# A change to a kernel

A Trainium2 kernel in raw Bass. Each change is traced through the code before it is run; then its result is given, and at the end why.

## The inputs

The reference program's inputs, by name, type and shape:

~~~text
x: float32 [8, 112, 256]
ctx_512: float32 [8, 375, 128]
L0_attn_Wih_q: float32 [1024, 256]
L0_attn_Whh_q: float32 [1024, 256]
L0_attn_b_q: float32 [1024]
L0_attn_Wih_k: float32 [1024, 256]
L0_attn_Whh_k: float32 [1024, 256]
L0_attn_b_k: float32 [1024]
L0_attn_Wq1: float32 [64, 256]
L0_attn_bq1: float32 [64]
L0_attn_Wq2: float32 [1024, 64]
L0_attn_bq2: float32 [1024]
L0_attn_Wk1: float32 [64, 256]
L0_attn_bk1: float32 [64]
L0_attn_Wk2: float32 [256, 64]
L0_attn_bk2: float32 [256]
L0_attn_Wv: float32 [256, 256]
L0_attn_bv: float32 [256]
L0_attn_Wo: float32 [256, 1024]
L0_xattn_Wq: float32 [256, 256]
L0_xattn_bq: float32 [256]
L0_xattn_Wk: float32 [128, 256]
L0_xattn_bk: float32 [256]
L0_xattn_Wv: float32 [128, 256]
L0_xattn_bv: float32 [256]
L0_ffn_w_gate: int32 [768, 256]
L0_ffn_w_up: int32 [768, 256]
L0_ffn_w_down: int32 [256, 768]
L1_attn_Wq: float32 [256, 256]
L1_attn_bq: float32 [256]
L1_attn_Wk: float32 [256, 256]
L1_attn_bk: float32 [256]
L1_attn_Wv: float32 [256, 256]
L1_attn_bv: float32 [256]
L1_attn_Wo: float32 [256, 256]
L1_attn_bo: float32 [256]
L1_xattn_Wq: float32 [256, 256]
L1_xattn_bq: float32 [256]
L1_xattn_Wk: float32 [128, 256]
L1_xattn_bk: float32 [256]
L1_xattn_Wv: float32 [128, 256]
L1_xattn_bv: float32 [256]
L1_xattn_Wo: float32 [256, 256]
L1_xattn_bo: float32 [256]
L1_ffn_gate_w: float32 [9, 256]
L1_ffn_dyn_gate_w: float32 [8, 128, 256]
L1_ffn_dyn_up_w: float32 [8, 128, 256]
L1_ffn_dyn_down_w: float32 [8, 256, 128]
L1_ffn_sh_gate_w: float32 [1, 512, 256]
L1_ffn_sh_up_w: float32 [1, 512, 256]
L1_ffn_sh_down_w: float32 [1, 256, 512]
L2_attn_Wq: float32 [256, 1024]
L2_attn_Wk: float32 [256, 512]
L2_attn_Wv: float32 [256, 512]
L2_attn_Wo: float32 [1024, 256]
L2_xattn_ln1_g: float32 [256]
L2_xattn_ln1_b: float32 [256]
L2_xattn_ln2_g: float32 [256]
L2_xattn_ln2_b: float32 [256]
L2_xattn_a1_wq: float32 [16, 256, 32]
L2_xattn_a1_wk: float32 [16, 256, 32]
L2_xattn_a1_wv: float32 [16, 256, 32]
L2_xattn_a1_li1_w: float32 [512, 256]
L2_xattn_a1_li1_b: float32 [256]
L2_xattn_a1_lnx_g: float32 [256]
L2_xattn_a1_lnx_b: float32 [256]
L2_xattn_a1_lny_g: float32 [256]
L2_xattn_a1_lny_b: float32 [256]
L2_xattn_a1_ln3_g: float32 [256]
L2_xattn_a1_ln3_b: float32 [256]
L2_xattn_a1_li2_w: float32 [256, 1024]
L2_xattn_a1_li2_b: float32 [1024]
L2_xattn_a1_li3_w: float32 [1024, 256]
L2_xattn_a1_li3_b: float32 [256]
L2_xattn_a2_wq: float32 [16, 256, 32]
L2_xattn_a2_wk: float32 [16, 128, 32]
L2_xattn_a2_wv: float32 [16, 128, 32]
L2_xattn_a2_li1_w: float32 [512, 256]
L2_xattn_a2_li1_b: float32 [256]
L2_xattn_a2_lnx_g: float32 [256]
L2_xattn_a2_lnx_b: float32 [256]
L2_xattn_a2_lny_g: float32 [128]
L2_xattn_a2_lny_b: float32 [128]
L2_xattn_a2_ln3_g: float32 [256]
L2_xattn_a2_ln3_b: float32 [256]
L2_xattn_a2_li2_w: float32 [256, 1024]
L2_xattn_a2_li2_b: float32 [1024]
L2_xattn_a2_li3_w: float32 [1024, 256]
L2_xattn_a2_li3_b: float32 [256]
L2_ffn_w1_w: float32 [1024, 256]
L2_ffn_w1_s: float32 [1024]
L2_ffn_w2_w: float32 [1024, 256]
L2_ffn_w2_s: float32 [1024]
L2_ffn_h1_w: float32 [1024, 1024]
L2_ffn_h1_s: float32 [1024]
L2_ffn_h2_w: float32 [1024, 1024]
L2_ffn_h2_s: float32 [1024]
L2_ffn_w3_w: float32 [256, 1024]
L2_ffn_w3_s: float32 [256]
L3_attn_Wp: float32 [256, 40]
L3_attn_bp: float32 [40]
L3_attn_Wv: float32 [256, 256]
L3_attn_Wo: float32 [256, 256]
L3_xattn_Wq: float32 [256, 256]
L3_xattn_Wkv: float32 [512, 128]
L3_xattn_Wo: float32 [256, 256]
L3_ffn_gate_w: float32 [1024, 256]
L3_ffn_up_w: float32 [1024, 256]
L3_ffn_down_w: float32 [256, 1024]
L3_ffn_s_in: float32 [1]
L3_ffn_s_in_down: float32 [1]
~~~

## The kernel

This version passes the check below. Parts that the changes do not touch are left out, as marked.

~~~python
import numpy as np
import concourse.bass as bass
import concourse.mybir as mybir
from concourse.alu_op_type import AluOpType as ALU
F32 = mybir.dt.float32
BF16 = mybir.dt.bfloat16
I32 = mybir.dt.int32
ACT = mybir.ActivationFunctionType
AX = mybir.AxisListType.X
P = 128
B, S, D = 8, 112, 256
T = B * S
# ... lines 13 to 16 left out
HALF = B // 2
# ... lines 18 to 25 left out
    def up(self):
        self.sent += self.step
        return self.sem, self.step
# ... lines 29 to 86 left out
        self.gates_full = new("gates_full")
        self.gates_sum = new("gates_sum")
        self.gates_in = new("gates_in")
        self.act_sig = new("act_sig")
        self.act_tanh = new("act_tanh")
        self.cell_ready = new("cell_ready")
        self.tc_ready = new("tc_ready")
        self.h_parts = new("h_parts")
# ... lines 95 to 117 left out
        self.h_mid = new("h_mid")
        self.xw_in = new("xw_in")
        self.whh_scaled = new("whh_scaled")
# ... lines 121 to 133 left out
        self.mem, self.start, self.at, self.end = mem, start, start, start + words
# ... lines 135 to 159 left out
class Core:
    def __init__(self, nc, stack, ins, layouts, out):
        self.nc, self.stack, self.ins, self.layouts, self.out = nc, stack, ins, layouts, out
# ... lines 163 to 165 left out
        mem = stack.enter_context(nc.sbuf_tensor("memory", [P, words], F32))
        ps = stack.enter_context(nc.psum_tensor("banks", [P, 8, 512], F32))
        self.mem, self.banks = mem, ps
        self.bank = lambda n, parts=P, cols=512: ps[0:parts, n, 0:cols]
# ... lines 170 to 176 left out
        self.A = Region(mem, whole.at, 22528)
# ... lines 178 to 188 left out
        self.at = {}
        self.ring, self.ring_at = (), 0
    def load(self, pack, region):
        landed = Signal(self.nc, self.stack, f"{pack}_landed", 16)
        self.landed[pack] = landed
        first, arrays = region.at, {}
# ... lines 195 to 208 left out
        self.at[key] = n
# ... lines 210 to 242 left out
    SP, PE, A, V, G = nc.sync, nc.tensor, nc.scalar, nc.vector, nc.gpsimd
# ... lines 244 to 246 left out
    k.ident, k.causal, k.upper, k.spread = c["ident"], c["causal"], c["upper"], c["spread"]
# ... lines 248 to 254 left out
def norm_half_dve(k, half, src, xn, xT, before):
    nc, s, V, st = k.nc, k.s, k.nc.vector, k.stats4
# ... lines 257 to 267 left out
    for j in range(HALF):
        V.tensor_scalar(xn[:, j, :], src[:, half * HALF + j, :], st[:, j, 6:7], st[:, j, 9:10],
                        ALU.subtract, ALU.mult).then_inc(*s.xn_ready.up())
# ... lines 271 to 275 left out
    s, G, st = k.s, k.nc.gpsimd, k.stats4
# ... lines 277 to 280 left out
    s, PE = k.s, k.nc.tensor
# ... lines 282 to 290 left out
class Attention:
# ... lines 292 to 304 left out
        self.G = self.H // self.Q
# ... lines 306 to 321 left out
    def order(self):
# ... lines 323 to 325 left out
        for b in range(B):
            pieces = [(kind, b - 1, i) for kind, i in self.epilogue if b > 0]
            pieces += [(kind, b + 1, i) for kind, i in self.prologue if b + 1 < B]
            slots = Slots(pieces, self.gaps)
# ... lines 330 to 345 left out
    def scoring(self, b, g, slots):
        for h in range(self.Q):
            yield "scores", b, self.Q * g + h
            if slots and h < self.Q - 1 and (self.wide or h == self.Q // 2 - 1):
                yield from slots.next()
# ... lines 351 to 355 left out
        s, PE = self.s, self.nc.tensor
# ... lines 357 to 376 left out
    def pe(self):
        k, s, PE = self.k, self.s, self.nc.tensor
        H, Q, G, C, nk, hd = self.H, self.Q, self.G, self.C, self.nk, self.hd
        k.ring, k.ring_at = self.ring, 0
        self.pe_begin()
        for step, b, i in self.order():
# ... lines 383 to 485 left out
    def act(self):
        k, s, A = self.k, self.s, self.nc.scalar
        H, Q, G, C, nk = self.H, self.Q, self.G, self.C, self.nk
        self.act_begin()
        for step, b, i in self.order():
            u = self.bufs[b % 2]
            if step == "scores" and self.wide:
# ... lines 493 to 496 left out
                A.activation(self.P_both[gi % 2][:, n % Q, :], k.bank((b * H + n) % 3, S, nk), ACT.Exp,
                             bias=u["nmax"][:, n:n + 1], scale=1.0,
                             accum_out=u["total"][:, n:n + 1]).then_inc(*s.exp_done.up())
            elif step == "weigh":
# ... lines 501 to 508 left out
                for h in range(Q):
                    A.activation(P_sb[:, h, :], src[:, h, :], ACT.Exp, bias=u["nmax"][:, n + h:n + h + 1], scale=1.0,
                                 accum_out=u["total"][:, n + h:n + h + 1]).then_inc(*s.exp_done.up())
            elif step == "turn" and i[1] == 1:
# ... lines 513 to 517 left out
                A.copy(self.PT_both[gi % 2][0:rows, c, :], k.bank(4 + c, rows, Q * S)).then_inc(*s.pt_a.up())
            elif step == "k":
# ... lines 520 to 522 left out
                if self.k_bias is None:
                    A.copy(kT[:, t0:t0 + n, :], bk.rearrange("p (t n) -> p t n", t=n)).then_inc(*s.k_ready.up())
                else:
                    for t in range(n):
                        ins = A.activation(kT[:, t0 + t, :], bk[:, t * nk:(t + 1) * nk], ACT.Identity,
                                           bias=self.k_bias[:, t0 + t:t0 + t + 1], scale=1.0)
# ... lines 529 to 533 left out
    def dve(self):
        k, s, nc, V = self.k, self.s, self.nc, self.nc.vector
        H, Q, G, C, nk, hd = self.H, self.Q, self.G, self.C, self.nk, self.hd
        self.dve_begin()
        for step, b, i in self.order():
            u = self.bufs[b % 2]
            if step == "scores" and self.wide:
                n = i
                V.wait_ge(*s.sc_full(b * H + n + 1))
                V.tensor_reduce(u["nmax"][:, n:n + 1], k.bank((b * H + n) % 3, S, nk), AX, ALU.max,
                                negate=True).then_inc(*s.nmax_ready.up())
            elif step == "weigh":
# ... lines 546 to 558 left out
                V.tensor_reduce(u["nmax"][:, n:n + Q], src, AX, ALU.max, negate=True).then_inc(*s.nmax_ready.up())
# ... lines 560 to 573 left out
            elif step == "values" and self.spread:
# ... lines 575 to 578 left out
                own = k.bank(7, S, 512).rearrange("p (h x) -> p h x", x=hd)
                if Q * (Q + 1) <= 512 // hd:
                    V.tensor_copy(o[:, Q * g * hd:Q * (g + 1) * hd].rearrange("p (h d) -> p h d", h=Q),
                                  own[:, 0:Q * (Q + 1):Q + 1, :]).then_inc(*s.own_ready.up())
                else:
                    for h in range(Q):
                        ins = V.tensor_copy(o[:, (Q * g + h) * hd:(Q * g + h + 1) * hd], own[:, Q * h + h, :])
# ... lines 586 to 644 left out
    def dve_query(self, b, u, ps):
        s, V = self.s, self.nc.vector
# ... lines 647 to 649 left out
        if self.q_bias is None:
            V.tensor_scalar(q, ps, self.scale, None, ALU.mult).then_inc(*s.q_ready.up())
        else:
            V.scalar_tensor_tensor(out=q, in0=ps, scalar=self.scale,
# ... lines 654 to 656 left out
        s, V = self.s, self.nc.vector
# ... lines 658 to 662 left out
        s, V, x = self.s, self.nc.vector, self.k.x[:, b, :]
# ... lines 664 to 670 left out
        s, V, st = self.s, self.nc.vector, self.k.stats
# ... lines 672 to 677 left out
    def dve_norm(self, src, dst):
        s, V, st = self.s, self.nc.vector, self.k.stats
        V.wait_ge(*s.rstd_ready(s.stat_ready.count()))
        return V.tensor_scalar(dst, src, st[:, 6:7], st[:, 9:10], ALU.subtract, ALU.mult)
    def dve_turned(self, pt):
        self.nc.vector.tensor_copy(self.xT, pt).then_inc(*self.s.xT_ready.up())
    def pool(self):
        k, s, G = self.k, self.s, self.nc.gpsimd
        self.pool_begin()
        norms = 0
        for step, b, i in self.order():
# ... lines 689 to 706 left out
class Tiled(Attention):
# ... lines 708 to 721 left out
    def order(self):
# ... lines 723 to 730 left out
        for at, (b, g) in enumerate(groups):
# ... lines 732 to 760 left out
        k, s, PE = self.k, self.s, self.nc.tensor
# ... lines 762 to 815 left out
    def act_weigh(self, u, b, i, r):
        gi, n = 4 * b + i, self.head(i, r)
        self.nc.scalar.activation(self.P_both[gi % 2][:, r, :], self.k.bank(r, S, CK), ACT.Exp,
                                  bias=u["nmax"][:, 4 * i + r:4 * i + r + 1], scale=1.0,
                                  accum_out=u["total"][:, n:n + 1]).then_inc(*self.s.exp_done.up())
    def act_more(self, step, b, i, u):
        k, s, A = self.k, self.s, self.nc.scalar
# ... lines 823 to 833 left out
        elif step == "turn4" and i[1] == 0:
# ... lines 835 to 838 left out
            A.copy(self.PT_both[gi % 2][0:CR, c, :],
                   k.bank(k.at["turn", gi, c], CR, 4 * S)).then_inc(*s.pt_a.up())
        elif step == "inverse":
# ... lines 842 to 844 left out
            A.copy(self.R.rearrange("p t s -> p (t s)"),
# ... lines 846 to 848 left out
    def dve_more(self, step, b, i, u):
        k, s, V = self.k, self.s, self.nc.vector
        if step == "four":
            for h in range(2):
                V.wait_ge(*s.sc_full(2 * (4 * b + i) + h + 1))
                V.tensor_reduce(u["nmax"][:, 4 * i + 2 * h:4 * i + 2 * h + 2], k.banks[0:S, 2 * h:2 * h + 2, 0:CK], AX,
# ... lines 855 to 882 left out
        s, G = self.s, self.nc.gpsimd
# ... lines 884 to 894 left out
    def dve_parity(self):
        k, s, V = self.k, self.s, self.nc.vector
        V.tensor_reduce(self.parity, k.rows16.rearrange("p (r m) -> p m r", m=2), AX, ALU.add).then_inc(*s.vstep.up())
        V.wait_ge(*s.vstep.now())
        V.tensor_scalar(self.parity, self.parity, self.scale, None, ALU.mult).then_inc(*s.vstep.up())
# ... lines 900 to 910 left out
        s, V = self.s, self.nc.vector
# ... lines 912 to 922 left out
        s, V = self.s, self.nc.vector
# ... lines 924 to 934 left out
        s, V = self.s, self.nc.vector
# ... lines 936 to 945 left out
class TiledSelf(Tiled):
# ... lines 947 to 959 left out
    def order(self):
# ... lines 961 to 988 left out
        k, s, PE = self.k, self.s, self.nc.tensor
# ... lines 990 to 1026 left out
    def act_more(self, step, b, i, u):
        k, s, A = self.k, self.s, self.nc.scalar
        if step == "inverse":
            pass
        elif step == "weights":
# ... lines 1032 to 1034 left out
            for g in range(4):
                n = self.head(g, i)
                A.activation(self.P_all[:, i, g, :], k.bank(i, S, 4 * S)[:, g * S:(g + 1) * S], ACT.Exp,
                             bias=u["nmax"][:, 4 * i + g:4 * i + g + 1], scale=1.0,
                             accum_out=u["total"][:, n:n + 1]).then_inc(*s.exp_done.up())
        elif step == "turned":
            if i:
# ... lines 1042 to 1044 left out
                A.copy(self.PT_all[:, i, :], k.bank(4 + i % 2, S, 4 * S)).then_inc(*s.pt_a.up())
        else:
            super().act_more(step, b, i, u)
    def dve_more(self, step, b, i, u):
        k, s, V = self.k, self.s, self.nc.vector
        if step == "all":
            V.wait_ge(*s.sc_full(b + 1))
            for r in range(4):
                V.tensor_reduce(u["nmax"][:, 4 * r:4 * r + 4], k.bank(r, S, 4 * S).rearrange("p (g n) -> p g n", g=4), AX,
# ... lines 1054 to 1075 left out
        s, G = self.s, self.nc.gpsimd
# ... lines 1077 to 1083 left out
class Recurrence:
    GT = 8
    def __init__(self, k):
        self.k, self.nc, self.s = k, k.nc, k.s
        GT = self.GT
        self.w = k.load("l0a", k.A)
        k.after_pack = k.A.at
        self.whh = k.A.take(3, 2, KD, GT * P, dt=BF16)
        self.raw = k.load("l0a_whh", k.A)["whh"]
        self.bias = k.load("l0a_bias", k.biases)
        self.xW = Region(k.mem, k.Bm.start, 15360).take(2, S, GT * B)
        wk = k.work.rest()
        self.hs = wk.take(2, KD, B, S)
        self.xn = wk.take(HALF, D, parts=S)
        self.sums = wk.take(2, GT * B)
        self.gates = wk.take(2, 5, KD * B)
        self.prod = wk.take(2, 2, KD * B)
        self.tc = wk.take(2, KD * B)
        self.h = wk.take(2, 3, KD * B)
        self.upper = [self.h[:, l].rearrange("p s c -> p (s c)").bitcast(BF16).rearrange(
            "p (s c two) -> p s c two", s=3, two=2)[:, :, :, 1] for l in range(2)]
        flat = k.banks.rearrange("p n c -> p (n c)")
        self.slots = [flat[:, 1024 * l + 320:1024 * l + 576].rearrange("p (s c) -> p s c", s=4) for l in range(2)]
    def run(self):
        self.dve()
        self.pe()
        self.act()
        self.pool()
        self.k.close_stage()
    def pe(self):
        k, s, PE, GT, w, whh = self.k, self.s, self.nc.tensor, self.GT, self.w, self.whh
        for half in range(2):
            norm_half_pe(k, self.xn, half)
        PE.wait_ge(*k.landed["l0a"].now())
# ... lines 1118 to 1128 left out
        for t in range(S):
            for l in range(2):
                for part in (2, 1, 0):
                    if part == 2:
                        PE.wait_ge(*s.h_hi(max(2 * t + l, 1)))
                    elif part == 1 and t:
                        PE.wait_ge(*s.h_mid(2 * t + l - 1))
                    elif part == 0 and t:
                        PE.wait_ge(*s.h_parts(2 * t + l - 1))
                    for g in range(GT):
                        for j in range(KD):
                            ins = self.nc.tensor.matmul(
# ... lines 1141 to 1154 stand in the diff
            A.wait_ge(*s.whh_g(2 * l + 1))
            A.copy(self.whh[:, 1, l], self.raw[:, l]).then_inc(*s.whh_a.up())
        A.wait_ge(*s.gates_sum(4 * self.GT))
        for l in range(2):
# ... lines 1159 to 1167 stand in the diff
                A.activation(self.tc[:, l], self.gates[:, l, 0], ACT.Tanh, scale=0.5).then_inc(*s.tc_ready.up())
    def act_input(self, t, l):
        self.nc.scalar.copy(self.slots[l][:, 3, :], self.xW[:, l, t, :]).then_inc(*self.s.xw_in.up())
    def pool(self):
        k, s, G = self.k, self.s, self.nc.gpsimd
        for half in range(2):
            norm_half_pool(k, half)
        G.wait_ge(*k.landed["l0a_whh"].now())
        for l in range(2):
            G.wait_ge(*s.whh_a(2 * l + 1))
            G.tensor_tensor(self.raw[:, l], self.raw[:, l], self.whh[:, 0, l], ALU.subtract).then_inc(*s.whh_g.up())
            G.wait_ge(*s.whh_a(2 * l + 2))
            G.wait_ge(*s.whh_g(2 * l + 1))
# ... lines 1181 to 1186 stand in the diff
    def dve(self):
        k, s, V, GT = self.k, self.s, self.nc.vector, self.GT
        for half in range(2):
            norm_half_dve(k, half, k.x, self.xn, k.xnT[:, :, half * HALF:(half + 1) * HALF, :], half)
        V.wait_ge(*k.landed["l0a_bias"].now())
        for half in range(2):
            for n in range(2 * GT):
                l, g = divmod(n, GT)
                at = 2 * GT * half + n
# ... lines 1196 to 1246 stand in the diff
        self.k, self.nc, self.s = k, k.nc, k.s
        self.ring = (2, 3, 4, 5)
    def take_units(self, take):
        k = self.k
        self.P = [take(2, 4, S, parts=S) for _ in range(2)]
        self.PT = take(2, 4, S, parts=S)
        rows = Region(k.mem, k.small.at, 96)
        self.nmax, self.total, self.inv = ([rows.take(8, parts=S) for _ in range(2)] for _ in range(3))
    def pe(self):
        k, s, PE = self.k, self.s, self.nc.tensor
        k.ring, k.ring_at = self.ring, 0
        self.pe_begin()
        for step, b, i in self.order():
# ... lines 1260 to 1283 left out
    def act(self):
        k, s, A = self.k, self.s, self.nc.scalar
        for step, b, i in self.order():
            n = self.units * b + i
            if step == "exp":
                for h in range(2):
# ... lines 1290 to 1292 left out
                    for j in range(4):
                        at, weights = 4 * h + j, self.P[n % 2][:, h, j, :]
                        A.activation(weights, weights, ACT.Exp,
                                     bias=self.nmax[n % 2][:, at:at + 1], scale=1.0,
# ... lines 1297 to 1299 left out
    def dve(self):
        k, s, V = self.k, self.s, self.nc.vector
        self.dve_begin()
        for step, b, i in self.order():
            n = self.units * b + i
            if step == "max":
# ... lines 1306 to 1312 left out
                for h in range(2):
                    V.wait_ge(*s.masked(2 * n + h + 1))
                    V.tensor_reduce(self.nmax[n % 2][:, 4 * h:4 * h + 4], self.P[n % 2][:, h], AX, ALU.max,
# ... lines 1316 to 1327 left out
    def copy_turned(self, copy, n, h):
        k = self.k
        return copy(self.PT[:, h].rearrange("p j s -> p (j s)"), k.bank(k.at["turn", n, h], S, 4 * S))
    def pool(self):
        k, s, G = self.k, self.s, self.nc.gpsimd
        for step, b, i in self.order():
# ... lines 1334 to 1344 left out
class L0Attn(Causal):
# ... lines 1346 to 1350 left out
    def __init__(self, k, lstm):
        super().__init__(k)
        self.w, self.bias, self.hs = lstm.w, lstm.bias, lstm.hs
# ... lines 1354 to 1359 left out
    def order(self):
# ... lines 1361 to 1371 left out
        k, s, PE, w = self.k, self.s, self.nc.tensor, self.w
# ... lines 1373 to 1407 left out
    def act_more(self, step, b, i):
        k, s, A = self.k, self.s, self.nc.scalar
        if step == "values":
# ... lines 1411 to 1414 left out
            A.copy(self.oT[b % 2][:, 4 * i:4 * i + 4, :].rearrange("p t s -> p (t s)"),
                   k.bank(6 + n % 2, P, 4 * S)).then_inc(*s.oT_ready.up())
    def dve_begin(self):
        s, V = self.s, self.nc.vector
        V.tensor_scalar(self.bq2s, self.bias["bq2"], 0.125, None, ALU.mult).then_inc(*s.vstep.up())
        V.wait_ge(*s.vstep.now())
    def dve_more(self, step, b, i):
        k, s, V = self.k, self.s, self.nc.vector
        if step == "hid":
# ... lines 1424 to 1426 left out
            V.tensor_scalar(self.r1[:, i, :], k.bank(k.at["hid", b, i], 64, S),
                            self.bias[("bq1", "bk1")[i]][0:64, :], 0.0, ALU.add, ALU.max).then_inc(*s.hid_ready.up())
# ... lines 1429 to 1436 left out
        elif step == "keys":
# ... lines 1438 to 1440 left out
            V.tensor_tensor(self.kT[b % 2], k.bank(k.at["keys", b], P, 4 * S).rearrange("p (t s) -> p t s", t=4),
                            self.bias["bk2"].unsqueeze(2).broadcast_to([P, 4, S]), ALU.add).then_inc(*s.k_ready.up())
        elif step == "v":
# ... lines 1444 to 1446 left out
            V.tensor_tensor(self.v[b % 3], k.bank(k.at["v", b], S, D), self.bias["bv"][0:S, :],
# ... lines 1448 to 1455 left out
class CrossL0(Attention):
    H, nk, hd = 1, CK, D
    scale, qm, k_pieces = 1.0, None, KD
# ... lines 1459 to 1488 left out
        s, PE = self.s, self.nc.tensor
# ... lines 1490 to 1496 left out
        s, V, x = self.s, self.nc.vector, self.k.x[:, b, :]
# ... lines 1498 to 1500 left out
class Cross(Tiled):
    hd = 16
    scale, k_pieces, qm = 0.25, KD, None
# ... lines 1504 to 1534 left out
        k, s, V = self.k, self.s, self.nc.vector
# ... lines 1536 to 1542 left out
class L1Attn(TiledSelf):
    hd = 16
    scale, k_pieces, key_step, share, near, qm = 0.25, 1, 2, 0.6, True, None
# ... lines 1546 to 1569 left out
        k, s, PE = self.k, self.s, self.nc.tensor
# ... lines 1571 to 1580 left out
    def act_more(self, step, b, i, u):
        k, s, A = self.k, self.s, self.nc.scalar
        if step == "near":
            A.wait_ge(*s.near_full(b + 1))
            A.copy(u["near"].rearrange("p t s -> p (t s)"),
# ... lines 1586 to 1589 left out
        s, G = self.s, self.nc.gpsimd
# ... lines 1591 to 1596 left out
class L2Attn(Causal):
# ... lines 1598 to 1611 left out
    def order(self):
# ... lines 1613 to 1629 left out
        k, s, PE = self.k, self.s, self.nc.tensor
# ... lines 1631 to 1661 left out
    def act_more(self, step, b, i):
        k, s, A = self.k, self.s, self.nc.scalar
        if step == "turn":
            for h in range(2):
# ... lines 1666 to 1668 left out
                self.copy_turned(A.copy, b, h).then_inc(*s.pt_ready.up())
        elif step == "values":
            for h in range(2):
# ... lines 1672 to 1674 left out
                A.copy(self.oT[b % 2][:, 4 * h:4 * h + 4, :].rearrange("p t s -> p (t s)"),
                       k.bank(6 + h, P, 4 * S)).then_inc(*s.oT_ready.up())
        elif step == "v":
# ... lines 1678 to 1680 left out
            A.copy(self.v[b % 3], k.bank(k.at["v", b], S, self.KV * P)).then_inc(*s.v_ready.up())
        elif step == "xT":
# ... lines 1683 to 1685 left out
            A.copy(self.xT[b % 2].rearrange("p j s -> p (j s)"),
                   k.bank(k.at["xT", b], P, KD * S)).then_inc(*s.xT_ready.up())
    def dve_more(self, step, b, i):
        k, s, V, rope, tmp = self.k, self.s, self.nc.vector, self.rope, self.tmp
# ... lines 1690 to 1711 left out
        k, s, G = self.k, self.s, self.nc.gpsimd
# ... lines 1713 to 1720 left out
class L2Block(Attention):
    H, hd = 16, 32
    scale, qm = float(np.float32(32) ** np.float32(-0.5)), None
# ... lines 1724 to 1740 left out
        k, s, PE = self.k, self.s, self.nc.tensor
# ... lines 1742 to 1756 left out
        s, V = self.s, self.nc.vector
# ... lines 1758 to 1763 left out
        V = self.nc.vector
# ... lines 1765 to 1769 left out
        k, s, V = self.k, self.s, self.nc.vector
# ... lines 1771 to 1786 left out
    def act_more(self, step, b, i, u):
        k, s, A = self.k, self.s, self.nc.scalar
        if step == "v" and i in self.v_by_act:
            rows, F = self.chunks[i][1], self.w_v.shape[2]
            A.wait_ge(*s.v_full(self.C * b + i + 1))
            A.copy(u["v"][0:rows, i, :], k.bank(k.at["v", b, i], rows, F)).then_inc(*s.v_ready.up())
# ... lines 1793 to 1798 left out
        s, G = self.s, self.nc.gpsimd
# ... lines 1800 to 1812 left out
class L2Block1(L2Block, TiledSelf):
# ... lines 1814 to 1820 left out
    def __init__(self, k):
        self.keep = k.upper
# ... lines 1823 to 1841 left out
class L2Block2(L2Block, Tiled):
# ... lines 1843 to 1852 left out
    def __init__(self, k):
        super().__init__(k)
        take = buffers(Region(k.mem, k.after_acc, k.work.end - k.after_acc), k.a_hi, Region(k.mem, k.Bm.start, 8192))
# ... lines 1856 to 1879 left out
        k, s, PE = self.k, self.s, self.nc.tensor
# ... lines 1881 to 1889 left out
        k, s, V, cst, ctx = self.k, self.s, self.nc.vector, self.cst, self.ctx
# ... lines 1891 to 1908 left out
    def pool_more(self, step, b, i, u):
        s, G, cst = self.s, self.nc.gpsimd, self.cst
# ... lines 1911 to 1914 left out
        elif step == "cn":
# ... lines 1916 to 1918 left out
            for c in range(CC):
                ins = G.tensor_scalar(self.cn[0:CR, c, :], self.ctx[0:CR, c, :], cst[0:CR, c, 6:7], cst[0:CR, c, 9:10],
                                      ALU.subtract, ALU.mult)
# ... lines 1922 to 1924 left out
class L3Attn(Attention):
# ... lines 1926 to 1942 left out
    def order(self):
# ... lines 1944 to 1947 left out
    def pe(self):
        k, s, PE, w = self.k, self.s, self.nc.tensor, self.w
        k.ring, k.ring_at = self.ring, 0
        PE.wait_ge(*k.landed["l3a"].now())
        for step, b in self.order():
# ... lines 1953 to 1969 left out
            elif step == "feats":
                PE.wait_ge(*s.feat_ready(b + 1))
                bank = k.next_bank(("feats", b), s.q_ready(b + 1))
                flat = self.feat[i].rearrange("p h f -> p (h f)")
                for t in range(KD):
                    ins = k.tp(k.bank(bank, P, KD * S)[:, t * S:(t + 1) * S], flat[:, t * P:(t + 1) * P])
# ... lines 1976 to 2008 left out
    def act(self):
        k, s, A = self.k, self.s, self.nc.scalar
        A.wait_ge(*k.landed["l3a"].now())
        for step, b in self.order():
# ... lines 2013 to 2019 left out
            elif step == "paths":
# ... lines 2021 to 2023 left out
                A.activation(self.t[i].rearrange("p e h -> p (e h)"), k.bank(k.at["paths", b], S, self.H * DEPTH),
                             ACT.Tanh, bias=0.0, scale=0.5).then_inc(*s.path_ready.up())
            elif step == "feats":
# ... lines 2027 to 2031 left out
                A.activation(self.q[i].rearrange("p t s -> p (t s)"), bk, ACT.Copy, bias=0.0,
                             scale=self.w["coef"][:, 0:1]).then_inc(*s.q_ready.up())
            elif step == "scores":
# ... lines 2035 to 2037 left out
                A.activation(self.PT[i].rearrange("p r t s -> p r (t s)"), k.banks[0:S, 0:4, 0:KD * S], ACT.Exp,
                             bias=0.0, scale=1.0).then_inc(*s.exp_done.up())
    def dve(self):
        k, s, V = self.k, self.s, self.nc.vector
# ... lines 2042 to 2074 left out
        k, s, G = self.k, self.s, self.nc.gpsimd
# ... lines 2076 to 2100 left out
class Gated:
# ... lines 2102 to 2104 left out
    def gated_pe(self, i, xT, wg, wu):
        k, s, PE, n = self.k, self.s, self.nc.tensor, self.tiles
        flat = [xT[:, j].rearrange("p b s -> p (b s)") for j in range(KD)]
# ... lines 2108 to 2114 left out
    def gated_act(self, i, scale=None):
        k, s, A, n = self.k, self.s, self.nc.scalar, self.tiles
        for t in range(n):
# ... lines 2118 to 2123 left out
            else:
                A.activation(self.g_sb[:, t % 2, :], k.bank(bk, P, HT), ACT.Silu,
                             scale=scale[:, t:t + 1]).then_inc(*s.silu_ready.up())
    def gated_dve(self, i, h, scale=None):
        k, s, V, n = self.k, self.s, self.nc.vector, self.tiles
        for t in range(n):
            bk, at = self.HALF_BANKS[t % 3], n * i + t
            V.wait_ge(*s.silu_ready(at + 1))
            if scale is None:
                V.tensor_tensor(h[:, t, :], self.g_sb[:, t % 2, :], k.bank(bk + 1, P, HT),
                                ALU.mult).then_inc(*s.h_ready.up())
            else:
                V.scalar_tensor_tensor(out=h[:, t, :], in0=k.bank(bk + 1, P, HT), scalar=scale[:, t:t + 1],
# ... lines 2137 to 2140 left out
        at = HALF * i + j
# ... lines 2142 to 2144 left out
class L0Ffn(Gated):
# ... lines 2146 to 2162 left out
        s, PE = self.s, self.nc.tensor
# ... lines 2164 to 2171 left out
    def act(self):
        s, A = self.s, self.nc.scalar
        A.wait_ge(*self.k.landed["l0f"].now())
        A.activation(self.w["wg"], self.wi["wg"], ACT.Copy, scale=1.0 / 127.0)
        A.activation(self.w["wu"], self.wi["wu"], ACT.Copy, scale=1.0 / 127.0).then_inc(*s.whh_a.up())
# ... lines 2177 to 2179 left out
        k, s, V = self.k, self.s, self.nc.vector
# ... lines 2181 to 2190 left out
        s, G = self.s, self.nc.gpsimd
# ... lines 2192 to 2196 left out
class Chain:
    def __init__(self, k):
        self.s, self.V, self.A = k.s, k.nc.vector, k.nc.scalar
# ... lines 2200 to 2208 left out
    def copy(self, out, a):
        self.V.wait_ge(*self.s.vstep.now())
        self.V.tensor_copy(out, a).then_inc(*self.s.vstep.up())
    def red(self, out, a, op):
        self.V.wait_ge(*self.s.vstep.now())
        self.V.tensor_reduce(out, a, AX, op).then_inc(*self.s.vstep.up())
# ... lines 2215 to 2221 left out
class L1Ffn:
# ... lines 2223 to 2246 left out
        k, s, PE, E = self.k, self.s, self.nc.tensor, self.E
# ... lines 2248 to 2258 left out
        k, s, V, E = self.k, self.s, self.nc.vector, self.E
# ... lines 2260 to 2263 left out
    def route(self):
        k, s, nc, V, PE, E, take = self.k, self.s, self.nc, self.nc.vector, self.nc.tensor, self.E, self.take
# ... lines 2266 to 2270 left out
        size, prob, cum, a1, first, total = e3(), e1(), e1(), e1(), e1(), e1()
        turn = k.turn8[0:S, :].unsqueeze(1).broadcast_to([S, B, E])
        V.wait_ge(*s.route_out(2))
        c.copy(rest, sc)
# ... lines 2275 to 2277 left out
        for r in range(TOP):
            c.red(a1, rest, ALU.max)
            if r == 0:
                c.copy(first, a1)
                c.tt(t1, sc, wide(first), ALU.subtract)
# ... lines 2283 to 2293 left out
            c.tt(t2, wide(a1), sc, ALU.subtract)
            c.tt(t2, t2, t1, ALU.is_le)
            c.tt(t3, rest, wide(a1), ALU.subtract)
# ... lines 2297 to 2305 left out
            if r < TOP - 1:
                c.ts(t1, pick, MASKED, None, ALU.mult)
                c.tt(rest, rest, t1, ALU.add)
                c.tt(a1, a1, first, ALU.subtract)
# ... lines 2310 to 2313 left out
                else:
                    c.copy(cum, a1)
# ... lines 2316 to 2319 left out
        flat = t1.rearrange("p b e -> p (b e)")
        PE.wait_ge(*s.vstep.now())
        k.fill(2, s.rows_ready(1))
        PE.matmul(k.bank(2, S, B * E), k.prefix[0:S, :], flat, start=True, stop=True)
        k.fill(3, s.rows_ready(1))
        PE.matmul(k.bank(3, S, B * E), k.ones[0:S, 0:S], flat, start=True, stop=True).then_inc(*s.count_full.up())
# ... lines 2326 to 2337 left out
        c.copy(weight[:, :, E:E + 1], logits[:, :, E:E + 1])
        c.red(a1, weight, ALU.max)
        w9 = lambda a: a.unsqueeze(2).broadcast_to([S, B, E + 1])
        c.tt(weight, weight, w9(a1), ALU.subtract)
# ... lines 2342 to 2349 left out
    def experts_pe(self):
        k, s, PE, E, w, h = self.k, self.s, self.nc.tensor, self.E, self.w, self.h
# ... lines 2352 to 2354 left out
        for i in range(2):
            flat = [k.xnT[:, j, i * HALF:(i + 1) * HALF, :].rearrange("p b s -> p (b s)") for j in range(KD)]
            for u in range(U + 1):
                if u < U:
                    wg, wu, c = (w["dg"], w["du"], u) if u < E else (w["sg"], w["su"], u - E)
                    bk = (0, 2, 4)[u % 3]
                    for o, ww in ((0, wg), (1, wu)):
                        k.fill(bk + o, s.h_ready(U * i + u + 1))
                        ins = k.project(k.bank(bk + o, P, HT), [ww[:, j, c * P:(c + 1) * P] for j in range(KD)], flat)
# ... lines 2364 to 2375 left out
        k, s, A, U = self.k, self.s, self.nc.scalar, self.E + 4
# ... lines 2377 to 2383 left out
        k, s, V, E, U = self.k, self.s, self.nc.vector, self.E, self.E + 4
# ... lines 2385 to 2406 left out
class GeluBlock:
# ... lines 2408 to 2417 left out
    def pe(self):
        k, s, PE = self.k, self.s, self.nc.tensor
        for i in range(2):
            flat = [k.xnT[:, j, i * HALF:(i + 1) * HALF, :].rearrange("p b s -> p (b s)") for j in range(KD)]
            for t in range(8):
                k.fill(t % 4, s.h_ready(8 * i + t + 1))
                k.project(k.bank(t % 4, P, HT), [self.w2[:, j, t * P:(t + 1) * P] for j in range(KD)],
                          flat).then_inc(*s.up_full.up())
            PE.wait_ge(*s.h_ready(8 * i + 8))
            down_pe(k, i, self.h, self.w3)
    def act(self):
        k, s, A = self.k, self.s, self.nc.scalar
        for i in range(2):
            if i:
                A.wait_ge(*s.down_full(HALF))
            for t in range(8):
                A.wait_ge(*s.up_full(8 * i + t + 1))
                A.activation(self.h[:, t, :], k.bank(t % 4, P, HT), ACT.Gelu, bias=self.b2[:, t:t + 1],
                             scale=1.0).then_inc(*s.h_ready.up())
    def dve(self):
        k, s, V = self.k, self.s, self.nc.vector
# ... lines 2439 to 2447 left out
class L2Ffn(Gated):
# ... lines 2449 to 2483 left out
        k, s, PE = self.k, self.s, self.nc.tensor
# ... lines 2485 to 2495 left out
    def act(self):
        k, s, A = self.k, self.s, self.nc.scalar
        A.wait_ge(*k.landed["l2f_scales"].now())
        for i in range(2):
            self.gated_act(i, self.sc["s1"])
            for n, (dst, sc) in enumerate(((self.h2, self.sc["h1s"]), (self.h1, self.sc["h2s"]))):
                for t in range(8):
                    A.wait_ge(*s.hid_full(16 * i + 8 * n + t + 1))
                    A.activation(dst[:, t, :], k.bank(self.dense_bank(t), P, HT), ACT.Gelu,
                                 scale=sc[:, t:t + 1]).then_inc(*s.hid_ready.up())
# ... lines 2506 to 2508 left out
        k, s, V = self.k, self.s, self.nc.vector
# ... lines 2510 to 2527 left out
def four_bit_scales(k, src, gs, sc):
    c, V, s = Chain(k), k.nc.vector, k.s
    top, s8, c8 = sc[:, 0], sc[:, 1], sc[:, 2]
    V.wait_ge(*s.vstep.now())
    V.tensor_reduce(top, src.rearrange("p (n k) -> p n k", k=16), AX, ALU.max,
# ... lines 2533 to 2538 left out
    c.tt(s8, s8, c8, ALU.subtract)
# ... lines 2540 to 2550 left out
class FourBitWeights:
# ... lines 2552 to 2561 left out
        self.src = {n: w[n].rearrange("p o i -> p (o i)") for n in self.NAMES}
# ... lines 2563 to 2568 left out
    def dve_scales(self):
        k, s, V, w, gs, inv = self.k, self.s, self.nc.vector, self.k.packs["l3f"], self.gs, self.k.inv4
        V.tensor_copy(self.ident16, k.ident).then_inc(*s.wq_ready.up())
        V.wait_ge(*k.landed["l3f"].now())
        for n, name in enumerate(self.NAMES):
            ins = V.tensor_reduce(self.big[:, n:n + 1], self.src[name], AX, ALU.max, apply_absolute_value=True)
# ... lines 2575 to 2585 left out
        G, s = self.nc.gpsimd, self.s
        G.wait_ge(*s.rows_ready(1))
        G.partition_all_reduce(self.top, self.big, P, bass.bass_isa.ReduceOp.max).then_inc(*s.gstep.up())
    def dve(self, n):
        k, s, V, c = self.k, self.s, self.nc.vector, Chain(self.k)
# ... lines 2591 to 2595 left out
        c.tt(y, y, t, ALU.subtract)
# ... lines 2597 to 2605 left out
        k, s, PE = self.k, self.s, self.nc.tensor
# ... lines 2607 to 2616 left out
    def act(self, t):
        k, s, A = self.k, self.s, self.nc.scalar
        for n in self.turns(t):
            name, o = self.TURNS[n]
            A.wait_ge(*s.tp16_full(n + 1))
            A.copy(k.turned4[name][:, :, o * P:(o + 1) * P], self.bank(n, name)).then_inc(*s.tp16_done.up())
class L3Ffn:
# ... lines 2624 to 2636 left out
    def order(self):
# ... lines 2638 to 2651 left out
    def nth(self, step, i):
        return [x for x in self.order() if x[0] in ("rows", "hidden")].index((step, i))
# ... lines 2654 to 2661 left out
    def dve(self):
        k, s, V, st, w = self.k, self.s, self.nc.vector, self.k.stats4, self.w
        V.tensor_copy(self.ident16, k.ident).then_inc(*s.wq_ready.up())
        for step, i in self.order():
# ... lines 2666 to 2676 left out
            elif step == "rows":
                V.wait_ge(*s.rstd_ready(i + 1))
                for j in range(HALF):
                    V.tensor_scalar(self.xn[:, j, :], k.x[:, i * HALF + j, :], st[:, j, 6:7], st[:, j, 9:10],
                                    ALU.subtract, ALU.mult).then_inc(*s.vstep.up())
# ... lines 2682 to 2695 left out
    def dve_four(self, n, src, gs):
        k, s, V = self.k, self.s, self.nc.vector
# ... lines 2698 to 2703 left out
        V.tensor_tensor(y, y, t, ALU.subtract).then_inc(*s.sums_ready.up())
    def pool(self):
        k, s, G, st = self.k, self.s, self.nc.gpsimd, self.k.stats4
        b3 = lambda a: a.rearrange("p (n k) -> p n k", k=16)
        n = 0
        for step, i in self.order():
# ... lines 2710 to 2721 left out
    def pe(self):
        k, s, PE, wT = self.k, self.s, self.nc.tensor, self.wT
        PE.wait_ge(*s.wq_ready(1))
        n = 0
        for step, i in self.order():
# ... lines 2727 to 2746 left out
        k, s, PE = self.k, self.s, self.nc.tensor
# ... lines 2748 to 2753 left out
    def act(self):
        k, s, A = self.k, self.s, self.nc.scalar
        n = 0
        for step, i in self.order():
            if step == "rows":
                n += 1
                A.wait_ge(*s.tp16_full(n))
                A.copy(self.xT[:, i].rearrange("p k (b s) -> p b k s", b=HALF),
                       self.turned(4).rearrange("p (b k) s -> p b k s", b=HALF)).then_inc(*s.xT_ready.up())
            elif step == "gate":
# ... lines 2764 to 2766 left out
                A.activation(self.sg.rearrange("p (h n) -> p h n", h=2), k.banks[0:S, 0:2, :], ACT.Silu,
                             scale=self.inv[0:S, 0:1]).then_inc(*s.silu_ready.up())
            elif step == "down":
# ... lines 2770 to 2773 left out
                A.copy(self.hT, self.turned(5)).then_inc(*s.h_kept.up())
def fetch_l0_l1(k):
    upper = Region(k.mem, k.Bm.start + 5000, 15360 - 5000)
    k.packs["l0x"] = k.load("l0x", upper)
    k.packs["l0f"] = k.load("l0f", upper)
    layer0_end = upper.at
    k.packs["l1a"] = k.load("l1a", upper)
    k.extra_late = Region(k.mem, k.Bm.start, layer0_end - k.Bm.start)
def plan_l1_l2(k):
    k.a_late = Region(k.mem, k.A.start, 22528)
    words = sum(int(np.prod(shape)) for pack in ("l1x", "l1f", "l2a") for _, shape in k.layouts[pack])
# ... lines 2785 to 2803 left out
def run_stage(k, name):
# ... lines 2805 to 2834 left out
    elif name == "l2_ffn":
        k.nc.sync.wait_ge(*k.s.stage_done.now())
        b = sum(int(np.prod(shape)) for pack in ("l3a", "l3x", "l3f") for _, shape in k.layouts[pack])
# ... lines 2838 to 2856 left out
def lay_out(i):
# ... lines 2858 to 2872 left out
    packs["consts"] = {
        "ident": np.eye(P, dtype=np.float32),
        "causal": pad(c32(np.where(dist >= 0, 0.0, MASKED))),
        "upper": pad(c32(dist < 0)),
        "rows16": c32(np.arange(P)[:, None] // 16 == np.arange(8)),
        "rows32": c32(np.arange(P)[:, None] // 32 == np.arange(4)),
        "rows64": c32(np.arange(P)[:, None] // 64 == np.arange(2)),
        "prefix": pad(c32(dist.T >= 0)),
        "ones": np.ones((P, S), np.float32),
# ... lines 2882 to 2888 stand in the diff
    packs["l0a"] = {
        "wih": both("Wih"),
        "wq1": inout(f("L0_attn_Wq1").T), "wk1": inout(f("L0_attn_Wk1").T),
        "wq2": pad(f("L0_attn_Wq2").T),
        "wk2": pad(np.stack([wk2, wk2], 1).reshape(512, 64).T),
        "wv": inout(f("L0_attn_Wv").T), "wo": inout(f("L0_attn_Wo").T),
    }
    bk2 = f("L0_attn_bk2").reshape(4, 64)
    packs["l0a_whh"] = {"whh": both("Whh")}
    packs["l0a_bias"] = {
        "b_lstm": np.concatenate([col(gates(f("L0_attn_b_q"))[:, 0]), col(gates(f("L0_attn_b_k"))[:, 0])], 1),
# ... lines 2900 to 2975 left out
    ins = {k: nc.dram_tensor(f"in_{k}", a.shape, mybir.dt.from_np(a.dtype), kind="ExternalInput").ap()
           for k, a in arrays.items()}
# ... lines 2978 to 2981 left out
~~~

## The check

Each version is built for the chip and then run in the instruction-level simulator with its race detector on. The run must end, and the outputs must be finite and agree with the reference within bounds. A version can fail by a data race, a semaphore race, a deadlock, NaN or inf, wrong values, a read of memory that it has not written, or a refusal by the build. The simulator fills memory that was never written with NaN and refuses most reads of bytes that still belong to an earlier tile. The race detector takes semaphore waits and drains, with what follows from them, as order. Queue order serves between TensorE's matmuls and transposes, except in the row-tile case below; on another engine it does not order a compute instruction's write after an earlier compute instruction's read, whatever the distance. It also counts as data races, when nothing orders them, two engines on one PSUM bank and 32-partition quadrant, reads included; two matmuls from different row tiles of one tiling mode into one bank and quadrant; and two Pool instructions in which different Q7 cores both read or both write the same 16 partitions, the cores being counted from each operand's start partition. A wait on an engine's compute instruction covers its earlier compute instructions. Most reads of SBUF or PSUM bytes last written under another tensor's name are refused, padding included.

## Change 1, to the kernel above

~~~diff
--- before.py
+++ after.py
@@ -1141,14 +1141,17 @@
                                 self.slots[l][:, part:3, g * B:(g + 1) * B], whh[:, part, l, j, g * P:(g + 1) * P],
                                 self.upper[l][:, 0:3 - part, j * B:(j + 1) * B], start=part == 2 and g == 0 and j == 0,
                                 stop=j == KD - 1 and part == 0, skip_group_check=True)
+                        if part == 0 and g == 5:
+                            ins.then_inc(*s.gates_full.up())
                 ins.then_inc(*s.gates_full.up())
     def act(self):
         k, s, A = self.k, self.s, self.nc.scalar
         A.wait_ge(*k.landed["l0a_whh"].now())
         for l in range(2):
-            A.activation(self.raw[:, l, :, 0:6 * P], self.raw[:, l, :, 0:6 * P], ACT.Copy, scale=0.25)
-            A.activation(self.raw[:, l, :, 6 * P:8 * P], self.raw[:, l, :, 6 * P:8 * P], ACT.Copy,
-                         scale=0.5).then_inc(*s.whh_scaled.up())
+            for at, n, scale in ((0, 4, 0.25), (4, 2, 0.5), (6, 2, 0.25)):
+                blocks = self.raw[:, l, :, at * P:(at + n) * P]
+                ins = A.activation(blocks, blocks, ACT.Copy, scale=scale)
+            ins.then_inc(*s.whh_scaled.up())
         for l in range(2):
             A.wait_ge(*s.whh_scaled(l + 1))
             A.copy(self.whh[:, 0, l], self.raw[:, l]).then_inc(*s.whh_a.up())
@@ -1159,9 +1162,12 @@
             self.act_input(0, l)
         for t in range(S):
             for l in range(2):
-                A.wait_ge(*s.gates_in(2 * t + l + 1))
-                A.activation(self.gates[:, l, 1:5, :].rearrange("p g c -> p (g c)"), self.sums[:, l],
+                n = 2 * t + l
+                A.wait_ge(*s.gates_in(2 * n + 1))
+                A.activation(self.gates[:, l, 1:4, :].rearrange("p g c -> p (g c)"), self.sums[:, l, 0:6 * B],
                              ACT.Tanh).then_inc(*s.act_tanh.up())
+                A.wait_ge(*s.gates_in(2 * n + 2))
+                A.activation(self.gates[:, l, 4, :], self.sums[:, l, 6 * B:8 * B], ACT.Tanh).then_inc(*s.act_tanh.up())
                 if t + 1 < S:
                     self.act_input(t + 1, l)
                 A.wait_ge(*s.cell_ready(2 * t + l + 1))
@@ -1181,6 +1187,9 @@
             G.tensor_tensor(self.whh[:, 2, l], self.raw[:, l], self.whh[:, 1, l], ALU.subtract).then_inc(*s.whh_g.up())
         for t in range(S):
             for l in range(2):
+                h, upper = self.h[:, l], self.upper[l]
+                G.wait_ge(*s.h_mid(2 * t + l + 1))
+                G.tensor_tensor(h[:, 2], h[:, 1], upper[:, 1], ALU.subtract).then_inc(*s.h_parts.up())
                 G.wait_ge(*s.h_hi(2 * t + l + 2))
                 G.tensor_scalar(self.hs[:, l, :, :, t], self.h[:, l, 0].rearrange("p (k b) -> p k b", k=KD), 0.5, None,
                                 ALU.mult).then_inc(*s.h_kept.up())
@@ -1196,51 +1205,50 @@
                 V.wait_ge(*s.up_full(at + 1))
                 dst = self.xW[:, l].rearrange("p t (g b) -> p g b t", g=GT)[:, g, half * HALF:(half + 1) * HALF, :]
                 V.tensor_scalar(dst, k.bank(at % 4, P, HT).rearrange("p (b t) -> p b t", b=HALF),
-                                self.bias["b_lstm"][:, n:n + 1], 0.5 if g < 6 else 1.0, ALU.add,
+                                self.bias["b_lstm"][:, n:n + 1], 1.0 if g in (4, 5) else 0.5, ALU.add,
                                 ALU.mult).then_inc(*s.gates_sum.up())
         V.memset(self.gates, 0.0)
         V.memset(self.h, 0.0).then_inc(*s.h_hi.up())
         V.wait_ge(*s.h_hi(1))
         for t in range(S):
-            self.dve_gates(t, 0)
+            self.dve_gates(t, 0, 0, 6)
+            self.dve_gates(t, 0, 6, 8)
             self.dve_cells(t, 0)
-            self.dve_gates(t, 1)
+            self.dve_gates(t, 1, 0, 6)
             self.dve_state(t, 0)
             self.dve_middle(t, 0)
+            self.dve_gates(t, 1, 6, 8)
             self.dve_cells(t, 1)
-            self.dve_low(t, 0)
             self.dve_state(t, 1)
             self.dve_middle(t, 1)
-            self.dve_low(t, 1)
-    def dve_gates(self, t, l):
+    def dve_gates(self, t, l, first, end):
         s, V = self.s, self.nc.vector
-        V.wait_ge(*s.xw_in(2 * t + l + 1))
-        V.wait_ge(*s.gates_full(2 * t + l + 1))
-        V.tensor_reduce(self.sums[:, l], self.slots[l].rearrange("p s c -> p c s"), AX,
+        if first == 0:
+            V.wait_ge(*s.xw_in(2 * t + l + 1))
+        V.wait_ge(*s.gates_full(2 * (2 * t + l) + 1 + (first > 0)))
+        V.tensor_reduce(self.sums[:, l, first * B:end * B],
+                        self.slots[l][:, :, first * B:end * B].rearrange("p s c -> p c s"), AX,
                         ALU.add).then_inc(*s.gates_in.up())
     def dve_cells(self, t, l):
         s, V, gates, prod = self.s, self.nc.vector, self.gates[:, l], self.prod[:, l]
-        V.wait_ge(*s.act_tanh(2 * t + l + 1))
-        V.scalar_tensor_tensor(out=prod, in0=gates[:, 1:3, :], scalar=1.0, in1=gates[:, 0:5:4, :], op0=ALU.add,
+        V.wait_ge(*s.act_tanh(2 * (2 * t + l) + 1))
+        V.scalar_tensor_tensor(out=prod, in0=gates[:, 1:3, :], scalar=1.0, in1=gates[:, 0:4:3, :], op0=ALU.add,
                                op1=ALU.mult).then_inc(*s.vstep.up())
         V.wait_ge(*s.vstep.now())
         V.scalar_tensor_tensor(out=gates[:, 0], in0=prod[:, 0], scalar=0.5, in1=prod[:, 1], op0=ALU.mult,
                                op1=ALU.add).then_inc(*s.cell_ready.up())
     def dve_state(self, t, l):
         s, V = self.s, self.nc.vector
+        V.wait_ge(*s.act_tanh(2 * (2 * t + l) + 2))
         V.wait_ge(*s.tc_ready(2 * t + l + 1))
         if t:
             V.wait_ge(*s.h_kept(2 * t + l - 1))
-        V.scalar_tensor_tensor(out=self.h[:, l, 0], in0=self.gates[:, l, 3], scalar=1.0, in1=self.tc[:, l], op0=ALU.add,
+        V.scalar_tensor_tensor(out=self.h[:, l, 0], in0=self.gates[:, l, 4], scalar=1.0, in1=self.tc[:, l], op0=ALU.add,
                                op1=ALU.mult).then_inc(*s.h_hi.up())
     def dve_middle(self, t, l):
         s, V, h, upper = self.s, self.nc.vector, self.h[:, l], self.upper[l]
         V.wait_ge(*s.h_hi(2 * t + l + 2))
         V.tensor_tensor(h[:, 1], h[:, 0], upper[:, 0], ALU.subtract).then_inc(*s.h_mid.up())
-    def dve_low(self, t, l):
-        s, V, h, upper = self.s, self.nc.vector, self.h[:, l], self.upper[l]
-        V.wait_ge(*s.h_mid(2 * t + l + 1))
-        V.tensor_tensor(h[:, 2], h[:, 1], upper[:, 1], ALU.subtract).then_inc(*s.h_parts.up())
 class Causal(Attention):
     units = 1
     def __init__(self, k):
@@ -2882,7 +2890,7 @@
         "turn8": row(c32(8 - np.arange(8))),
         "spread": pad(c32((1.0 - 0.6) * near.T)),
     }
-    order = [1, 0, 3, 2]
+    order = [1, 0, 2, 3]
     gates = lambda w: w.reshape(4, D, -1)[order].reshape(4 * D, -1)
     both = lambda n: np.stack([inout(gates(f(f"L0_attn_{n}_q")).T), inout(gates(f(f"L0_attn_{n}_k")).T)], 1)
     wk2 = f("L0_attn_Wk2").reshape(4, 64, 64)
~~~

### Trace

1. The diff, hunk by hunk.
 a. `Recurrence.pe`: an extra `gates_full` increment on the last matmul of `part == 0 and g == 5`; PSUM `slots[l]`.
 b. `act` scaling: `raw[:, l]` in three column blocks (4, 2, 2 tiles of P) scaled 0.25, 0.5, 0.25; `whh_scaled` on the last.
 c. `act` loop: two Tanh per (t, l), on sums columns 0:48 and 48:64, waiting `gates_in(2n+1)` and `gates_in(2n+2)`.
 d. `pool`: the low part `h[:, 2]` is computed here, incrementing `h_parts`.
 e. `dve`: bias scale by tile; `dve_gates` split in two ranges; `dve_cells` and `dve_state` re-indexed; `dve_low` removed.
 f. Host gate order becomes `[1, 0, 2, 3]`.

2. Bank geometry. `slots[l]` is `flat[:, 1024 * l + 320:1024 * l + 576]`, split as s=4, so 64 columns a slot. With l=0, slots 0, 1 and 2 are columns 320:384, 384:448 and 448:512, all in bank 0. Slot 3 is 512:576, the start of bank 1. With l=1 these are banks 2 and 3. So the matmuls, which write `self.slots[l][:, part:3, g * B:(g + 1) * B]`, land in bank 2l, while ACT's `act_input` writes only bank 2l+1.

3. PE at t=0, l=0. Parts run 2, 1, 0; each runs g=0..7. In part 0, after g=5 j=last, `gates_full` goes to 1. The queue then holds g=6 and g=7 of part 0, KD matmuls each, writing slots 0:3 at columns 48:56 and 56:64 of each slot: bank 0. The last of them takes `gates_full` to 2. The two increments sit on different matmuls, so no instruction is incremented twice. For general n=2t+l the values are 2n+1 and 2n+2; for t=111, l=1, n=223 and the values are 447 and 448.

4. DVE at t=0, l=0, first=0. It waits `xw_in(1)`, then `gates_full(2 * 0 + 1 + 0)` = 1. It then reduces `self.slots[l][:, :, first * B:end * B]`, columns 0:48 of slots 0..3, over all 128 partitions: bank 0 and bank 1. Question: what orders this read against the g=6 and g=7 matmuls of part 0? The wait covers PE only up to g=5. Between that increment and the g=6 matmul PE has no wait at all; the waits sit at the part heads, before the g loop. Nothing on the DVE side waits for value 2 before the first reduce. The bytes are disjoint (0:48 against 48:64), but the bank is the same and the matmul output is P partitions, hence all four quadrants. The Trainium skill's PSUM page says a TensorE write and a VectorE read on one bank and quadrant at once is a collision even with disjoint columns, and that the guard must be by bank. The check counts it too. This is an unordered pair.

5. Does a later trip close it? Middle trip t=50, l=1, n=101: DVE waits `gates_full(203)`, PE's g=6 and g=7 go to bank 2, and the read is of banks 2 and 3. Same pair. At t=111, l=1 the wait is 447 and two g groups remain. Before the change the single increment came after g=7, and DVE waited for it, so the pair was ordered. The split removed that order.

6. Second reduce: wait 2n+2 covers all of PE's work for n. PE's next write to bank 2l is at t+1, behind `h_hi(2 * (t+1) + l)`, which is the state write of (t, l), after both reduces on DVE. `dve_state` waits `act_tanh(2n+2)`, which follows `gates_in(2n+2)`, so the second reduce is complete. That side is ordered.

7. Gate arithmetic. Order `[1, 0, 2, 3]` swaps the last two blocks of the earlier layout: tiles 4,5 are now the tanh gate and 6,7 the output gate. The weight scales (0.25 for 0..3 and 6..7, 0.5 for 4..5) match, as do the bias multipliers, 1.0 for g in (4, 5). `gates[:, 0:4:3, :]` is rows 0 and 3, cell and tanh gate, paired with rows 1:3. State reads row 4. 48 columns fill rows 1:4 at 16 each, and 16 fill row 4. Values agree.

8. Deadlock check. DVE does both reduces of l=0, then cells, which needs `act_tanh(2n+1)`. ACT's order is tanh a, tanh b, input, cell wait, tc. For l=1, DVE does the first reduce, then state(t,0), which needs `tc_ready(2t+1)`; ACT reaches it from cells(t,0), already issued. Then ACT waits `gates_in` 2n+1 for l=1, already given, and 2n+2, given by the later reduce. PE for (t,1) needs `h_hi(2t+1)`, `h_mid(2t)` and `h_parts(2t)`, all of the earlier trip. No cycle.

9. ACT writes `slots[l][:, 3]` for t+1 after `gates_in(2n+2)`, so both reduces have read the old input. Bank 2l+1 has no PE writer in this loop. Ordered.

10. Pool's low part: it waits `h_mid(2t+l+1)`, then reads `h[:, 1]` and the upper half of it and writes `h[:, 2]`. All SBUF, legal for GpSimd, 128 partitions each, so every core stays in its own partitions. Could it overwrite `h[:, 2]` while PE still reads its upper half? The `h_mid` of trip t follows DVE's second reduce, which waited `gates_full(2n+2)` for the matmuls that read it. DVE's next overwrite of `h[:, 1]` comes after PE work that waited `h_parts`. `hs` is still read behind `h_hi(2t+l+2)`. Closed.

11. Removed block `dve_low` had one wait, `h_mid(2t+l+1)`; Pool carries the same one. `scale` blocks in ACT are disjoint in columns, and `whh_scaled` on the last covers the earlier two for its waiters.

12. Weighing. The only fault is steps 4 and 5: the early reduce reads bank 2l while PE's part-0 g=6 and g=7 matmuls into that bank are unordered with it, on every one of the 224 trips. No build refusal or deadlock is visible before it, and values would otherwise be right. The forecast is a PSUM bank conflict reported at the first step of the recurrence.

Verdict before the run: it fails with a data race (chance of passing: 3 in 100).

### Result

The version failed with a data race.

~~~text
PsumBankConflict: PSUM bank conflict (core 0): DVE READ(banks) and the earlier PE WRITE(banks) both use PSUM bank 0, partitions 0-31, and nothing orders them: the earlier instruction is PE instruction #128 and engine DVE is only synchronized with PE instructions through #124.
Prior Instruction I-3710 :  PE Matmult out=[dt.float32@banks_set+376:[[4096, 128], [64, 3], [1, 8]]] in=[dt.bfloat16@memory_set+100777:[[106200, 128], [32, 3], [2, 8]], dt.bfloat16@memory_set+33816:[[106200, 128], [1, 128]]] start_tensor_calc=False stop_tensor_calc=True tile_size=(128, 128) tile_position=(0, 0)  update:S[gates_full]++1
Current Instruction I-180 : DVE TensorReduce wait:S[gates_full]>=1 out=[dt.float32@memory_set+49996:[[53100, 128], [1, 48]]] in=[dt.float32@banks_set+320:[[4096, 128], [1, 48], [64, 4]]] op=AluOpType.add axis=AxisListType.X  update:S[gates_in]++1
~~~

## Trying a fix

Step 4 found it. The matmul's output at `banks_set+376` is 320 + 56, slot 0 of g=7, PE instruction #128. The reduce from `banks_set+320` waits only `S[gates_full]>=1`, which covers PE through #124. Both use bank 0, so tiles 6 and 7 need banks of their own.

~~~diff
--- before.py
+++ after.py
@@ -1104,5 +1104,5 @@
             "p (s c two) -> p s c two", s=3, two=2)[:, :, :, 1] for l in range(2)]
         flat = k.banks.rearrange("p n c -> p (n c)")
-        self.slots = [flat[:, 1024 * l + 320:1024 * l + 576].rearrange("p (s c) -> p s c", s=4) for l in range(2)]
+        self.slots = [flat[:, 1024 * l + 320:1024 * l + 576].rearrange("p (s c) -> p s c", s=4) for l in range(4)]
     def run(self):
         self.dve()
@@ -1139,6 +1139,8 @@
                         for j in range(KD):
                             ins = self.nc.tensor.matmul(
-                                self.slots[l][:, part:3, g * B:(g + 1) * B], whh[:, part, l, j, g * P:(g + 1) * P],
-                                self.upper[l][:, 0:3 - part, j * B:(j + 1) * B], start=part == 2 and g == 0 and j == 0,
+                                self.slots[l + 2 * (g > 5)][:, part:3, g * B:(g + 1) * B],
+                                whh[:, part, l, j, g * P:(g + 1) * P],
+                                self.upper[l][:, 0:3 - part, j * B:(j + 1) * B],
+                                start=part == 2 and g in (0, 6) and j == 0,
                                 stop=j == KD - 1 and part == 0, skip_group_check=True)
                         if part == 0 and g == 5:
@@ -1174,5 +1176,7 @@
                 A.activation(self.tc[:, l], self.gates[:, l, 0], ACT.Tanh, scale=0.5).then_inc(*s.tc_ready.up())
     def act_input(self, t, l):
-        self.nc.scalar.copy(self.slots[l][:, 3, :], self.xW[:, l, t, :]).then_inc(*self.s.xw_in.up())
+        A, c = self.nc.scalar, 6 * B
+        A.copy(self.slots[l][:, 3, 0:c], self.xW[:, l, t, 0:c])
+        A.copy(self.slots[l + 2][:, 3, c:], self.xW[:, l, t, c:]).then_inc(*self.s.xw_in.up())
     def pool(self):
         k, s, G = self.k, self.s, self.nc.gpsimd
@@ -1228,5 +1232,5 @@
         V.wait_ge(*s.gates_full(2 * (2 * t + l) + 1 + (first > 0)))
         V.tensor_reduce(self.sums[:, l, first * B:end * B],
-                        self.slots[l][:, :, first * B:end * B].rearrange("p s c -> p c s"), AX,
+                        self.slots[l + 2 * (first > 0)][:, :, first * B:end * B].rearrange("p s c -> p c s"), AX,
                         ALU.add).then_inc(*s.gates_in.up())
     def dve_cells(self, t, l):
~~~

Tiles 6 and 7 accumulate in banks 4 and 6, their inputs lie in banks 5 and 7, and the early reduce reads only banks 0 to 3. Each accumulating bank gets its own start, and one `xw_in` increment still covers both input copies. Earlier users of banks 4 to 7 should lie behind `h_hi(1)` and `gates_sum`. The risks are left-out bank users and a second fault that the first one hid; both look small. Chance of passing: 88 in 100.

The patched version passed the check.

The pass confirms that the early reduce no longer meets the g=6 and g=7 matmuls; the patched version was not run on a chip. The patch cures the fault and keeps the early Tanh. It costs four more banks and one more ACT copy per `act_input`. That banks 4 to 7 are free by then was a guess at left-out lines, which the forecast marks with "should"; the check raised nothing against it.

## Why change 1 failed

The deciding rule is in the Trainium skill's PSUM page: guard by bank and quadrant, not by address. Before the change, the single increment after g=7, for which DVE waited, protected these lines. That page measures `PSUM_COLLISION` with wrong read data when such accesses overlap, so on a chip the reduce could read wrong data too (this kernel was not run there).

The trace in hindsight. Step 4 decided it, and step 5's numbers recount correctly: n=101 gives 203, n=223 gives 447, and 2 * 112 = 224 trips. One aside is false: step 10 says "`hs` is still read behind `h_hi(2t+l+2)`", but `G.tensor_scalar(self.hs...` writes `hs` and reads `self.h[:, l, 0]`; its closure is unaffected. The first run stopped at the conflict, so it did not test steps 7 and 8. The patched version's pass, with no deadlock and with values within bounds, bears them out. Step 4 rested on no guess; the lines that make `gates_full(1)` a wait for 1 are left out, but the message shows that wait; step 7's 16 columns a row use `KD`, whose own line is left out.

To carry over. When a completion increment is moved earlier in a group of matmuls so that a reader can start on part of the result, check that the matmuls still to come write another PSUM bank or other quadrants, or are ordered after the read, since disjoint columns of one bank and quadrant still collide.
